# A change to a kernel

A Trainium2 kernel in Tile. Each change is traced through the code before it is run; then its result is given, and at the end why.

## The kernel

This version passes the check below.

~~~python
from contextlib import ExitStack
import concourse.bass as bass
import concourse.tile as tile
from concourse import mybir
from concourse.masks import make_identity
from concourse._compat import with_exitstack
F32 = mybir.dt.float32
F16 = mybir.dt.float16
BF16 = mybir.dt.bfloat16
I32 = mybir.dt.int32
U32 = mybir.dt.uint32
AF = mybir.ActivationFunctionType
ALU = mybir.AluOpType
AX = mybir.AxisListType
P = 128
N_TOK, TOK_D = 32, 300
N_MH, EMB = 20, 64
ROW = EMB + 1
D1, D2, D3 = 1024, 512, 256
PAIR = 2
BLOCK = PAIR * P
ROWS_S = N_MH + 1
GS = 6
GROUPS = 22
GP = GS * ROWS_S
TAIL = P - (GROUPS - 1) * GS
V = {1: 1000, 2: 5000, 3: 10000}
PARTNER = {1: ("oh3", 20), 2: ("oh1", 100), 3: ("oh2", 50)}
NL = {t: -(-(V[t] + PARTNER[t][1]) // P) for t in V}
BATCHES = {3: [2] * 11, 2: [4] * 5 + [2], 1: [8, 8, 6]}
PER_BANK = {3: 1, 2: 2, 1: 8}
G_O4 = TOK_D
G_W = TOK_D + EMB
G_E = G_W + 4
G_COLS = G_E + 6 * EMB
SLOT = {"e1": 0, "e2": 1, "e3": 2, "o1": 3, "o2": 4, "o3": 5}
PLACES = {3: ("e3", "o2"), 2: ("e2", "o1"), 1: ("e1", "o3")}
TOK_GROUP = 4
IDX_TILES = 2
TOKIDX_TILES = 8
def merge(main, side):
    tm = sum(w for w, _ in main) or 1.0
    ts = sum(w for w, _ in side) or 1.0
    i = j = 0
    am = as_ = 0.0
    while i < len(main) or j < len(side):
        if j >= len(side) or (i < len(main) and am / tm <= as_ / ts):
            am += main[i][0]
            main[i][1]()
            i += 1
        else:
            as_ += side[j][0]
            side[j][1]()
            j += 1
@with_exitstack
def kernel_body(
    ctx: ExitStack,
    tc: tile.TileContext,
    idx_tok: bass.AP,
    idx_mh: bass.AP,
    cst: bass.AP,
    off: bass.AP,
    word: bass.AP,
    oh4: bass.AP,
    tab1: bass.AP,
    tab2: bass.AP,
    tab3: bass.AP,
    tabo: bass.AP,
    w1: bass.AP,
    b1: bass.AP,
    w2: bass.AP,
    b2: bass.AP,
    w3: bass.AP,
    b3: bass.AP,
    wd: bass.AP,
    bd: bass.AP,
    out: bass.AP,
):
    nc = tc.nc
    NT = out.shape[0] // P
    issued = {}
    def keep(ins):
        prev = issued.get(ins.ins.engine)
        if prev is not None:
            tc.add_manual_dep(
                ins.ins,
                prev.name,
                mybir.DependencyInfo(mybir.DependencyClass.NoSync, mybir.DependencyReason.DATA),
                reason="issue order",
            )
        issued[ins.ins.engine] = ins.ins
        return ins
    M1, M2 = D1 // P, D2 // P
    const = ctx.enter_context(tc.tile_pool(name="const", bufs=1))
    idxp = ctx.enter_context(tc.tile_pool(name="idx", bufs=2))
    tmpp = ctx.enter_context(tc.tile_pool(name="tmp", bufs=1))
    tokp = ctx.enter_context(tc.tile_pool(name="tok", bufs=5))
    gp = ctx.enter_context(tc.tile_pool(name="g", bufs=4))
    hotp = ctx.enter_context(tc.tile_pool(name="hot", bufs=3))
    cntp = ctx.enter_context(tc.tile_pool(name="cnt", bufs=1))
    ps_c = ctx.enter_context(tc.tile_pool(name="ps_c", bufs=3, space=bass.MemoryType.PSUM))
    ps_s = ctx.enter_context(tc.tile_pool(name="ps_s", bufs=2, space=bass.MemoryType.PSUM))
    ps_t = ctx.enter_context(tc.tile_pool(name="ps_t", bufs=1, space=bass.MemoryType.PSUM))
    ps_h = ctx.enter_context(tc.tile_pool(name="ps_h", bufs=2, space=bass.MemoryType.PSUM))
    chunk_rows = [
        [(0, 128)],
        [(128, 256)],
        [(256, 300), (684, 748)],
        [(300, 428)],
        [(428, 556)],
        [(556, 684)],
    ]
    chunk_k = [sum(b - a for a, b in rows) for rows in chunk_rows]
    NK = len(chunk_rows)
    tok_tiles = {}
    def tok_index(i):
        q = i // TOKIDX_TILES
        if q not in tok_tiles:
            n = min(TOKIDX_TILES, NT - q * TOKIDX_TILES)
            it = idxp.tile([P, TOKIDX_TILES, N_TOK + 1], I32, name="it")
            nc.sync.dma_start(
                out=it[:, :n, :], in_=idx_tok[:, q * TOKIDX_TILES : q * TOKIDX_TILES + n, :]
            )
            tok_tiles[q] = it
        return tok_tiles[q][:, i % TOKIDX_TILES, :].bitcast(U32)
    tok_index(0)
    cst_sb = const.tile([P, 5], F32, name="cst_sb")
    nc.sync.dma_start(out=cst_sb, in_=cst)
    off_sb = const.tile([P, IDX_TILES * 3 * GROUPS], I32, name="off_sb")
    nc.sync.dma_start(out=off_sb, in_=off)
    n_iota = NL[3] * GS
    iota_i = tmpp.tile([P, n_iota], I32, name="iota_i")
    nc.gpsimd.iota(iota_i, pattern=[[1, n_iota]], base=0, channel_multiplier=0)
    iota = const.tile([P, n_iota], F16, name="iota")
    keep(nc.vector.tensor_copy(iota, iota_i))
    ident = const.tile([P, P], F32, name="ident")
    make_identity(nc, ident)
    mh_tiles = {}
    def mh_index(i):
        q = i // IDX_TILES
        if q not in mh_tiles:
            shape = [GP, IDX_TILES, 3, GROUPS]
            raw = tmpp.tile(shape, I32, name="raw")
            nc.sync.dma_start(out=raw, in_=idx_mh[:, q * IDX_TILES : (q + 1) * IDX_TILES])
            v = tmpp.tile(shape, I32, name="v")
            n = IDX_TILES * 3 * GROUPS
            keep(nc.vector.tensor_tensor(
                v.rearrange("p a b c -> p (a b c)"),
                raw.rearrange("p a b c -> p (a b c)"),
                off_sb[:GP],
                ALU.add,
            ))
            hl = tmpp.tile([GP, 2, n], I32, name="hl")
            vf = v.rearrange("p a b c -> p (a b c)")
            keep(nc.vector.tensor_scalar(hl[:, 0, :], vf, P - 1, None, ALU.bitwise_and))
            keep(nc.vector.tensor_scalar(hl[:, 1, :], vf, 7, None, ALU.logical_shift_right))
            hl16 = idxp.tile([GP, 2, n, 2], F16, name="hl16")
            keep(nc.vector.tensor_copy(hl16[:, 0], hl[:, 0, :].unsqueeze(2).to_broadcast([GP, n, 2])))
            keep(nc.vector.tensor_scalar(
                hl16[:, 1],
                hl[:, 1, :].unsqueeze(2).to_broadcast([GP, n, 2]),
                float(GS),
                cst_sb[:GP, 0:1],
                ALU.mult,
                ALU.add,
            ))
            mh_tiles[q] = hl16.rearrange("p k (a b c) e -> p k a b c e", a=IDX_TILES, b=3)
        return mh_tiles[q][:, :, i % IDX_TILES]
    mh_index(0)
    tabs, tabo_sb = {}, const.tile([P, 3, 3, EMB], BF16, name="tabo_sb")
    for t in (3, 2, 1):
        tabs[t] = const.tile([P, NL[t], 3 * ROW], BF16, name=f"tab{t}_sb")
    def split(dst3, src):
        keep(nc.scalar.activation(dst3(0), src, AF.Copy))
        keep(nc.vector.tensor_tensor(src, src, dst3(0), ALU.subtract))
        keep(nc.scalar.activation(dst3(1), src, AF.Copy))
        keep(nc.vector.tensor_tensor(dst3(2), src, dst3(1), ALU.subtract))
    CH = 10
    with tc.tile_pool(name="stage", bufs=4) as stp:
        for t, src in ((3, tab3), (2, tab2), (1, tab1)):
            for c in range(0, NL[t], CH):
                n = min(CH, NL[t] - c)
                st = stp.tile([P, CH, ROW], F32, name="st")
                nc.sync.dma_start(
                    out=st[:, :n, :],
                    in_=src[:, c * ROW : (c + n) * ROW].rearrange("p (c d) -> p c d", d=ROW),
                )
                tb = tabs[t][:, c : c + n, :]
                emb = tb[:, :, 0 : 3 * EMB].rearrange("p c (l d) -> p c l d", d=EMB)
                split(lambda l: emb[:, :, l, :], st[:, :n, 0:EMB])
                split(lambda l: tb[:, :, 3 * EMB + l : 3 * EMB + l + 1], st[:, :n, EMB:ROW])
        st = stp.tile([P, CH, ROW], F32, name="st")
        so = st[:, 0:3, 0:EMB]
        nc.sync.dma_start(out=so, in_=tabo.rearrange("p (t d) -> p t d", d=EMB))
        split(lambda l: tabo_sb[:, :, l, :], so)
    w1_sb = const.tile([P, NK, D1], F32, name="w1_sb")
    for k, rows in enumerate(chunk_rows):
        at = 0
        for a, b in rows:
            nc.sync.dma_start(out=w1_sb[at : at + b - a, k, :], in_=w1[a:b, :])
            at += b - a
    w2_sb = const.tile([P, M1, D2], F32, name="w2_sb")
    nc.sync.dma_start(out=w2_sb, in_=w2.rearrange("(k p) m -> p k m", p=P))
    w3_sb = const.tile([P, M2, D3], F32, name="w3_sb")
    nc.sync.dma_start(out=w3_sb, in_=w3.rearrange("(k p) m -> p k m", p=P))
    wd_sb = const.tile([P, D3], F32, name="wd_sb")
    nc.sync.dma_start(out=wd_sb, in_=wd.to_broadcast([P, D3]))
    b3_sb = const.tile([P, D3], F32, name="b3_sb")
    nc.sync.dma_start(out=b3_sb, in_=b3.to_broadcast([P, D3]))
    b1_sb = const.tile([P, M1], F32, name="b1_sb")
    nc.sync.dma_start(out=b1_sb, in_=b1)
    b2_sb = const.tile([P, M2], F32, name="b2_sb")
    nc.sync.dma_start(out=b2_sb, in_=b2)
    bd_sb = const.tile([P, 1], F32, name="bd_sb")
    nc.sync.dma_start(out=bd_sb, in_=bd.to_broadcast([P, 1]))
    logits = const.tile([P, NT], F32, name="logits")
    hp = ctx.enter_context(tc.tile_pool(name="h", bufs=1))
    gs = {}
    def gather(dst, table, index):
        keep(nc.gpsimd.indirect_dma_start(
            out=dst,
            out_offset=None,
            in_=table,
            in_offset=bass.IndirectOffsetOnAxis(ap=index, axis=0),
        ))
    def token_steps(i):
        g = gp.tile([P, G_COLS], F32, name="g")
        gs[i] = g
        it = tok_index(i)
        state = {}
        def group(q):
            def run():
                rows = tokp.tile([P, TOK_GROUP * TOK_D], F32, name="tok_rows")
                for t in range(TOK_GROUP):
                    j = q * TOK_GROUP + t
                    gather(rows[:, t * TOK_D : (t + 1) * TOK_D], word, it[:, j : j + 1])
                if q == 0:
                    state["acc"] = rows
                    return
                if q == N_TOK // TOK_GROUP - 1:
                    gather(g[:, G_O4 : G_O4 + ROW], oh4, it[:, N_TOK : N_TOK + 1])
                acc = state["acc"]
                keep(nc.vector.tensor_add(acc, acc, rows))
                if q == N_TOK // TOK_GROUP - 1:
                    h = TOK_GROUP * TOK_D // 2
                    keep(nc.vector.tensor_add(acc[:, 0:h], acc[:, 0:h], acc[:, h : 2 * h]))
                    keep(nc.vector.tensor_add(g[:, 0:TOK_D], acc[:, 0:TOK_D], acc[:, TOK_D : 2 * TOK_D]))
            return run
        return [group(q) for q in range(N_TOK // TOK_GROUP)]
    batches = []
    for i in range(NT):
        for t in (3, 2, 1):
            at = 0
            for n in BATCHES[t]:
                batches.append((i, t, at, n))
                at += n
    built = {}
    LEAD = 2
    build_next = [0]
    def build(k):
        i, t, at, n = batches[k]
        ix = mh_index(i)[:, :, t - 1, at : at + n, :]
        hot = hotp.tile([P, 8 * P], BF16, name="hot_h")
        keep(nc.vector.tensor_tensor(
            hot[:GP, : n * P].rearrange("p (g a e) -> p g a e", g=n, e=2),
            iota[:GP, 0:P]
            .rearrange("p (a e) -> p a e", e=2)
            .unsqueeze(1)
            .to_broadcast([GP, n, P // 2, 2]),
            ix[:, 0].unsqueeze(2).to_broadcast([GP, n, P // 2, 2]),
            ALU.is_equal,
        ))
        w = NL[t] * GS
        low = hotp.tile([P, 2 * NL[3] * GS + 12], BF16, name="hot_l")
        keep(nc.vector.tensor_tensor(
            low[:GP, : n * w].rearrange("p (g a e) -> p g a e", g=n, e=2),
            iota[:GP, 0:w]
            .rearrange("p (a e) -> p a e", e=2)
            .unsqueeze(1)
            .to_broadcast([GP, n, w // 2, 2]),
            ix[:, 1].unsqueeze(2).to_broadcast([GP, n, w // 2, 2]),
            ALU.is_equal,
        ))
        built[k] = (hot, low)
    counts = {}
    def count_steps(i, t):
        base = i * sum(len(b) for b in BATCHES.values())
        base += {3: 0, 2: len(BATCHES[3]), 1: len(BATCHES[3]) + len(BATCHES[2])}[t]
        w = NL[t] * GS
        cnt = cntp.tile([P, NL[t], P], BF16, name=f"cnt{t}")
        counts[t] = cnt
        steps = []
        for b, n in enumerate(BATCHES[t]):
            k = base + b
            for c in range(0, n, PER_BANK[t]):
                m = min(PER_BANK[t], n - c)
                def run(k=k, c=c, m=m, first=(c == 0)):
                    if first:
                        while build_next[0] <= min(k + LEAD, len(batches) - 1):
                            build(build_next[0])
                            build_next[0] += 1
                    at = batches[k][2]
                    hot, low = built[k]
                    ps = ps_c.tile([P, 512], F32, name="pc")
                    full = 0
                    for x in range(m):
                        lhs = hot[:, (c + x) * P : (c + x + 1) * P]
                        rhs = low[:, (c + x) * w : (c + x + 1) * w]
                        if at + c + x < GROUPS - 1:
                            keep(nc.tensor.matmul(
                                ps[:, x * w : (x + 1) * w], lhs[:GP], rhs[:GP], start=True, stop=True
                            ))
                            full += 1
                        else:
                            kk = TAIL * ROWS_S
                            keep(nc.tensor.matmul(
                                ps[:, x * w : x * w + NL[t] * TAIL],
                                lhs[:kk],
                                rhs[:kk].rearrange("p (l s) -> p l s", s=GS)[:, :, 0:TAIL],
                                start=True,
                                stop=True,
                            ))
                    s0 = (at + c) * GS
                    if full:
                        keep(nc.scalar.activation(
                            cnt[:, :, s0 : s0 + full * GS].rearrange(
                                "p l (x s) -> p x l s", s=GS
                            ),
                            ps[:, 0 : full * w].rearrange("p (x l s) -> p x l s", x=full, s=GS),
                            AF.Copy,
                        ))
                    if full < m:
                        keep(nc.scalar.activation(
                            cnt[:, :, s0 + full * GS : P],
                            ps[:, full * w : full * w + NL[t] * TAIL].rearrange(
                                "p (l s) -> p l s", s=TAIL
                            ),
                            AF.Copy,
                        ))
                steps.append((m * max(w / 2.4, 28.0), run))
        return steps
    def table_steps(i, t):
        steps = []
        state = {}
        cnt = counts[t]
        def mm(lo):
            def run():
                if lo == 0:
                    state["acc"] = ps_s.tile([P, 512], F32, name="acc")
                keep(nc.tensor.matmul(
                    state["acc"][:, 0 : 3 * ROW],
                    cnt[:, lo, :],
                    tabs[t][:, lo, :],
                    start=(lo == 0),
                    stop=(lo == NL[t] - 1),
                ))
            return run
        def finish():
            acc = state["acc"]
            g = gs[i]
            keep(nc.tensor.matmul(
                acc[:, 3 * ROW : 3 * ROW + 3 * EMB],
                cnt[:, NL[t] - 1, :],
                tabo_sb[:, t - 1].rearrange("p l d -> p (l d)"),
                start=True,
                stop=True,
            ))
            a, b = (SLOT[x] for x in PLACES[t])
            blocks = g[:, G_E:G_COLS].rearrange("p (x d) -> p x d", d=EMB)
            keep(nc.vector.tensor_reduce(
                blocks[:, a : b + 1 : b - a, :],
                acc[:, 0 : 6 * ROW]
                .rearrange("p (x e) -> p x e", x=2)[:, :, 0 : 3 * EMB]
                .rearrange("p x (l d) -> p x d l", d=EMB),
                AX.X,
                ALU.add,
            ))
            keep(nc.vector.tensor_reduce(
                g[:, G_W + t : G_W + t + 1], acc[:, 3 * EMB : 3 * ROW], AX.X, ALU.add
            ))
        for lo in range(NL[t]):
            steps.append((82.0, mm(lo)))
        steps.append((82.0, finish))
        return steps
    def chunk(g, k):
        if k < 2:
            return g[:, k * P : (k + 1) * P]
        if k == 2:
            return g[:, 2 * P : TOK_D + EMB]
        return g[:, G_E + (k - 3) * P : G_E + (k - 2) * P]
    def mlp_steps(j):
        tiles = [gs.pop(j * PAIR + s) for s in range(PAIR)]
        steps = []
        st = {}
        def trans(ks):
            def run():
                if "x" not in st:
                    st["x"] = hp.tile([P, NK, BLOCK], F32, name="x")
                x = st["x"]
                pt = ps_t.tile([P, 512], F32, name="pt")
                for c, k in enumerate(ks):
                    for s, g in enumerate(tiles):
                        at = c * BLOCK + s * P
                        if k == 0:
                            col = j * PAIR + s
                            keep(
                                nc.vector.tensor_reduce(
                                    logits[:, col : col + 1], g[:, G_W : G_W + 4], AX.X, ALU.add
                                )
                            )
                        keep(nc.tensor.transpose(pt[: chunk_k[k], at : at + P], chunk(g, k), ident))
                if ks == (0, 1):
                    keep(nc.scalar.activation(
                        x[:, 0:2, :],
                        pt.rearrange("p (k b) -> p k b", k=2),
                        AF.Copy,
                        scale=1.0 / N_TOK,
                    ))
                    return
                for c, k in enumerate(ks):
                    scale = {
                        2: cst_sb[: chunk_k[2], 1:2],
                        3: 1.0 / N_MH,
                        4: cst_sb[:, 2:3],
                        5: 1.0,
                    }[k]
                    keep(nc.scalar.activation(
                        x[: chunk_k[k], k, :],
                        pt[: chunk_k[k], c * BLOCK : (c + 1) * BLOCK],
                        AF.Copy,
                        scale=scale,
                    ))
            return run
        for ks in ((0, 1), (2, 3), (4, 5)):
            steps.append((4 * 110.0, trans(ks)))
        def layer(src, dst, weights, bias, kks, n_out):
            for m in range(n_out):
                for k, kk in enumerate(kks):
                    def run(m=m, k=k, kk=kk):
                        if dst not in st:
                            st[dst] = hp.tile([P, n_out, BLOCK], F32, name=dst)
                        if k == 0:
                            st["ph"] = ps_h.tile([P, BLOCK], F32, name="ph")
                        keep(nc.tensor.matmul(
                            st["ph"],
                            weights[:kk, k, m * P : (m + 1) * P],
                            st[src][:kk, k, :],
                            start=(k == 0),
                            stop=(k == len(kks) - 1),
                        ))
                        if k == len(kks) - 1:
                            keep(nc.scalar.activation(
                                st[dst][:, m, :], st["ph"], AF.Relu, bias=bias[:, m : m + 1]
                            ))
                    steps.append((440.0, run))
        layer("x", "h1", w1_sb, b1_sb, chunk_k, M1)
        layer("h1", "h2", w2_sb, b2_sb, [P] * M1, M2)
        for s in range(PAIR):
            for k in range(M2):
                def run(s=s, k=k):
                    if k == 0:
                        st["ph"] = ps_h.tile([P, D3], F32, name="ph")
                    keep(nc.tensor.matmul(
                        st["ph"],
                        st["h2"][:, k, s * P : (s + 1) * P],
                        w3_sb[:, k, :],
                        start=(k == 0),
                        stop=(k == M2 - 1),
                    ))
                    if k == M2 - 1:
                        h3 = hp.tile([P, D3], F32, name="h3")
                        keep(nc.vector.tensor_add(h3, st["ph"], b3_sb))
                        t3 = hp.tile([P, D3], F32, name="t3")
                        dot = hp.tile([P, 1], F32, name="dot")
                        keep(nc.vector.scalar_tensor_tensor(
                            t3, h3, 0.0, wd_sb, ALU.max, ALU.mult
                        ))
                        keep(nc.vector.tensor_reduce(dot, t3, AX.X, ALU.add))
                        c = j * PAIR + s
                        keep(nc.vector.tensor_add(logits[:, c : c + 1], logits[:, c : c + 1], dot))
                steps.append((440.0, run))
        return steps
    def cut(steps, n):
        total = sum(w for w, _ in steps)
        parts, acc = [[] for _ in range(n)], 0.0
        for w, f in steps:
            parts[min(int(acc / total * n), n - 1)].append((w, f))
            acc += w
        return parts
    backlog = []
    def phase(main, side, tok):
        mlp = backlog.pop(0) if backlog else []
        seq = []
        merge(
            [(w, lambda w=w, f=f: seq.append((w, f))) for w, f in main],
            [(w, lambda w=w, f=f: seq.append((w, f))) for w, f in side],
        )
        seq2 = []
        merge(
            [(w, lambda w=w, f=f: seq2.append((w, f))) for w, f in seq],
            [(w, lambda w=w, f=f: seq2.append((w, f))) for w, f in mlp],
        )
        merge(seq2, [(1.0, f) for f in tok])
    for i in range(NT + 1):
        side = []
        if i > 0:
            side = table_steps(i - 1, 2) + table_steps(i - 1, 1)
        if i < NT:
            tok = token_steps(i)
            phase(count_steps(i, 3), side, tok[:4])
        else:
            phase([], side, [])
        if i > 0 and i % PAIR == 0:
            backlog.extend(cut(mlp_steps(i // PAIR - 1), 2 * PAIR))
        if i < NT:
            main = count_steps(i, 2) + count_steps(i, 1)
            phase(main, table_steps(i, 3), tok[4:])
    while backlog:
        phase([], [], [])
    po = ps_t.tile([P, 512], F32, name="pt")
    keep(nc.tensor.transpose(po[:NT, 0:P], logits, ident))
    y = hp.tile([NT, P], F32, name="y")
    keep(nc.scalar.activation(y, po[:NT, 0:P], AF.Sigmoid, bias=bd_sb[:NT, :]))
    nc.sync.dma_start(out=out.rearrange("(t p) o -> t (p o)", p=P), in_=y)
def kernel(**inputs):
    import numpy as np
    import concourse.bacc as bacc
    from concourse.bass_utils import run_bass_kernel_spmd
    a = {k: np.asarray(v) for k, v in inputs.items()}
    def w(name):
        return a["L0_rec_" + name]
    batch = a["r_token_idx"].shape[0]
    nt = batch // P
    laid = {}
    tok = np.concatenate([a["r_token_idx"], a["r_oh4_idx"][:, None]], axis=1)
    laid["idx_tok"] = tok.reshape(nt, P, N_TOK + 1).transpose(1, 0, 2)
    groups = []
    for t in (1, 2, 3):
        x = np.concatenate([a[f"r_mh{t}_idx"], a[f"r_{PARTNER[t][0]}_idx"][:, None]], axis=1)
        x = x.reshape(nt, P, ROWS_S)
        x = np.concatenate([x, np.zeros((nt, GROUPS * GS - P, ROWS_S), x.dtype)], axis=1)
        groups.append(x.reshape(nt, GROUPS, GP))
    laid["idx_mh"] = np.stack(groups, axis=1).transpose(3, 0, 1, 2)
    p = np.arange(P)
    cst = np.zeros((P, 5), np.float32)
    cst[:, 0] = p // ROWS_S
    cst[:, 1] = np.where(p < TOK_D - 2 * P, 1.0 / N_TOK, 1.0)
    cst[:, 2] = np.where(p < EMB, 1.0 / N_MH, 1.0)
    laid["cst"] = cst
    off = np.stack([np.where(p % ROWS_S == N_MH, V[t], 0) for t in (1, 2, 3)], axis=1)
    off = np.broadcast_to(off[:, None, :, None], (P, IDX_TILES, 3, GROUPS))
    laid["off"] = off.reshape(P, -1).astype(np.int32)
    laid["word_emb"] = w("word_emb")
    laid["oh4"] = np.concatenate([w("emb_oh4"), w("wide_oh4")], axis=1)
    ohs = []
    for t in (1, 2, 3):
        name, n = PARTNER[t]
        x = np.zeros((NL[t] * P, ROW), np.float32)
        x[: V[t], :EMB] = w(f"emb_mh{t}")
        x[: V[t], EMB:] = w(f"wide_mh{t}")
        x[V[t] : V[t] + n, EMB:] = w(f"wide_{name}")
        laid[f"tab{t}"] = x.reshape(NL[t], P, ROW).transpose(1, 0, 2).reshape(P, NL[t] * ROW)
        o = np.zeros((P, EMB), np.float32)
        at = V[t] % P
        o[at : at + n] = w(f"emb_{name}")
        ohs.append(o)
    laid["tabo"] = np.concatenate(ohs, axis=1)
    laid["W1"], laid["b1"] = w("W1"), w("b1").reshape(-1, P).T
    laid["W2"], laid["b2"] = w("W2"), w("b2").reshape(-1, P).T
    laid["W3"], laid["b3"] = w("W3"), w("b3").reshape(1, -1)
    laid["Wd"] = w("Wd").reshape(1, -1)
    laid["bd"] = w("bd").reshape(1, 1)
    nc = bacc.Bacc("TRN2", target_bir_lowering=False, num_devices=1)
    arrays, args = {}, []
    for name, x in laid.items():
        x = np.ascontiguousarray(x)
        arrays[f"in_{name}_dram"] = x
        args.append(
            nc.dram_tensor(
                f"in_{name}_dram", x.shape, mybir.dt.from_np(x.dtype), kind="ExternalInput"
            ).ap()
        )
    args.append(nc.dram_tensor("out_0_dram", (batch, 1), F32, kind="ExternalOutput").ap())
    with tile.TileContext(nc) as tc:
        kernel_body(tc, *args)
    r = run_bass_kernel_spmd(nc, [arrays], core_ids=[0])
    return r.results[0]["out_0_dram"]
~~~

## The check

Each version is built for the chip and then run in the instruction-level simulator with its race detector on. The run must end, and the outputs must be finite and agree with the reference within bounds. A version can fail by a data race, a semaphore race, a deadlock, NaN or inf, wrong values, a read of memory that it has not written, or a refusal by the build. The simulator fills memory that was never written with NaN and refuses most reads of bytes that still belong to an earlier tile. Tile gives a tile its slot at its first write; tiles of one tag take their slots in the order in which the code first writes them, while other ready work may be reordered; a deadlock over slots is found when the kernel is built.

## Change 1, to the kernel above

~~~diff
--- before.py
+++ after.py
@@ -27,17 +27,21 @@
 V = {1: 1000, 2: 5000, 3: 10000}
 PARTNER = {1: ("oh3", 20), 2: ("oh1", 100), 3: ("oh2", 50)}
 NL = {t: -(-(V[t] + PARTNER[t][1]) // P) for t in V}
-BATCHES = {3: [2] * 11, 2: [4] * 5 + [2], 1: [8, 8, 6]}
-PER_BANK = {3: 1, 2: 2, 1: 8}
+BATCHES = {3: [2] * 11, 2: [4] * 5 + [2], 1: [6, 6, 6, 4]}
+PER_BANK = {3: 1, 2: 2, 1: 6}
 G_O4 = TOK_D
-G_W = TOK_D + EMB
-G_E = G_W + 4
-G_COLS = G_E + 6 * EMB
+G_E = G_O4 + ROW
+G_COLS = G_E + 6 * ROW
 SLOT = {"e1": 0, "e2": 1, "e3": 2, "o1": 3, "o2": 4, "o3": 5}
+WIDE_IN_FRONT = ("mh1", "mh3", "oh2")
 PLACES = {3: ("e3", "o2"), 2: ("e2", "o1"), 1: ("e1", "o3")}
 TOK_GROUP = 4
+SP_EVERY, SP_FIRST = 7, 5
+SP_GROUP = 4
 IDX_TILES = 2
 TOKIDX_TILES = 8
+def special_tiles(nt):
+    return list(range(SP_FIRST, nt, SP_EVERY))
 def merge(main, side):
     tm = sum(w for w, _ in main) or 1.0
     ts = sum(w for w, _ in side) or 1.0
@@ -58,10 +62,13 @@
     tc: tile.TileContext,
     idx_tok: bass.AP,
     idx_mh: bass.AP,
+    idx_sp: bass.AP,
     cst: bass.AP,
     off: bass.AP,
     word: bass.AP,
     oh4: bass.AP,
+    mh3: bass.AP,
+    oh2: bass.AP,
     tab1: bass.AP,
     tab2: bass.AP,
     tab3: bass.AP,
@@ -97,11 +104,12 @@
     tokp = ctx.enter_context(tc.tile_pool(name="tok", bufs=5))
     gp = ctx.enter_context(tc.tile_pool(name="g", bufs=4))
     hotp = ctx.enter_context(tc.tile_pool(name="hot", bufs=3))
+    hp = ctx.enter_context(tc.tile_pool(name="h", bufs=1))
+    spp = ctx.enter_context(tc.tile_pool(name="sp", bufs=3))
     cntp = ctx.enter_context(tc.tile_pool(name="cnt", bufs=1))
     ps_c = ctx.enter_context(tc.tile_pool(name="ps_c", bufs=3, space=bass.MemoryType.PSUM))
     ps_s = ctx.enter_context(tc.tile_pool(name="ps_s", bufs=2, space=bass.MemoryType.PSUM))
-    ps_t = ctx.enter_context(tc.tile_pool(name="ps_t", bufs=1, space=bass.MemoryType.PSUM))
-    ps_h = ctx.enter_context(tc.tile_pool(name="ps_h", bufs=2, space=bass.MemoryType.PSUM))
+    ps_h = ctx.enter_context(tc.tile_pool(name="ps_h", bufs=3, space=bass.MemoryType.PSUM))
     chunk_rows = [
         [(0, 128)],
         [(128, 256)],
@@ -123,13 +131,16 @@
             )
             tok_tiles[q] = it
         return tok_tiles[q][:, i % TOKIDX_TILES, :].bitcast(U32)
+    special = special_tiles(NT)
     tok_index(0)
+    isp_i = const.tile([P, max(len(special), 1), N_MH + 1], I32, name="isp_i")
+    isp_sb = isp_i.bitcast(U32)
     cst_sb = const.tile([P, 5], F32, name="cst_sb")
     nc.sync.dma_start(out=cst_sb, in_=cst)
     off_sb = const.tile([P, IDX_TILES * 3 * GROUPS], I32, name="off_sb")
     nc.sync.dma_start(out=off_sb, in_=off)
     n_iota = NL[3] * GS
-    iota_i = tmpp.tile([P, n_iota], I32, name="iota_i")
+    iota_i = gp.tile([P, G_COLS], F32, name="g").bitcast(I32)[:, :n_iota]
     nc.gpsimd.iota(iota_i, pattern=[[1, n_iota]], base=0, channel_multiplier=0)
     iota = const.tile([P, n_iota], F16, name="iota")
     keep(nc.vector.tensor_copy(iota, iota_i))
@@ -167,54 +178,74 @@
             mh_tiles[q] = hl16.rearrange("p k (a b c) e -> p k a b c e", a=IDX_TILES, b=3)
         return mh_tiles[q][:, :, i % IDX_TILES]
     mh_index(0)
-    tabs, tabo_sb = {}, const.tile([P, 3, 3, EMB], BF16, name="tabo_sb")
+    tabs, tabo_sb = {}, const.tile([P, 3, 3, ROW], BF16, name="tabo_sb")
     for t in (3, 2, 1):
         tabs[t] = const.tile([P, NL[t], 3 * ROW], BF16, name=f"tab{t}_sb")
-    def split(dst3, src):
-        keep(nc.scalar.activation(dst3(0), src, AF.Copy))
-        keep(nc.vector.tensor_tensor(src, src, dst3(0), ALU.subtract))
-        keep(nc.scalar.activation(dst3(1), src, AF.Copy))
-        keep(nc.vector.tensor_tensor(dst3(2), src, dst3(1), ALU.subtract))
-    CH = 10
-    with tc.tile_pool(name="stage", bufs=4) as stp:
-        for t, src in ((3, tab3), (2, tab2), (1, tab1)):
-            for c in range(0, NL[t], CH):
-                n = min(CH, NL[t] - c)
-                st = stp.tile([P, CH, ROW], F32, name="st")
-                nc.sync.dma_start(
-                    out=st[:, :n, :],
-                    in_=src[:, c * ROW : (c + n) * ROW].rearrange("p (c d) -> p c d", d=ROW),
-                )
-                tb = tabs[t][:, c : c + n, :]
-                emb = tb[:, :, 0 : 3 * EMB].rearrange("p c (l d) -> p c l d", d=EMB)
-                split(lambda l: emb[:, :, l, :], st[:, :n, 0:EMB])
-                split(lambda l: tb[:, :, 3 * EMB + l : 3 * EMB + l + 1], st[:, :n, EMB:ROW])
-        st = stp.tile([P, CH, ROW], F32, name="st")
-        so = st[:, 0:3, 0:EMB]
-        nc.sync.dma_start(out=so, in_=tabo.rearrange("p (t d) -> p t d", d=EMB))
-        split(lambda l: tabo_sb[:, :, l, :], so)
+    def split_steps():
+        stages = [("h1", M1), ("x", NK), ("h2", M2)]
+        runs = []
+        for t, src in ((3, tab3), (2, tab2), (1, tab1), (0, tabo)):
+            c, end = 0, NL[t] if t else 3
+            while c < end:
+                n = min(stages[len(runs) % 3][1] * BLOCK // ROW, end - c)
+                parts = (tabs[t] if t else tabo_sb.rearrange("p t l d -> p t (l d)"))[:, c : c + n, :]
+                runs.append((parts.rearrange("p c (l d) -> p c l d", d=ROW), src, c, n))
+                c += n
+        staged = {}
+        def load(k):
+            if k >= len(runs):
+                return
+            _, src, c, n = runs[k]
+            name, cols = stages[k % 3]
+            st = hp.tile([P, cols, BLOCK], F32, name=name).rearrange("p a b -> p (a b)")
+            nc.sync.dma_start(out=st[:, : n * ROW], in_=src[:, c * ROW : (c + n) * ROW])
+            staged[k] = st[:, : n * ROW].rearrange("p (c d) -> p c d", d=ROW)
+        def step(k):
+            def run():
+                if k < len(runs):
+                    keep(nc.scalar.activation(runs[k][0][:, :, 0, :], staged[k], AF.Copy))
+                if k > 0:
+                    prev = runs[k - 1][0]
+                    keep(nc.scalar.activation(prev[:, :, 1, :], staged[k - 1], AF.Copy))
+                if k < len(runs):
+                    keep(
+                        nc.vector.tensor_tensor(
+                            staged[k], staged[k], runs[k][0][:, :, 0, :], ALU.subtract
+                        )
+                    )
+                if k > 0:
+                    keep(
+                        nc.vector.tensor_tensor(
+                            prev[:, :, 2, :], staged[k - 1], prev[:, :, 1, :], ALU.subtract
+                        )
+                    )
+                    load(k + 2)
+            return run
+        for k in range(3):
+            load(k)
+        return [(1.0, step(k)) for k in range(len(runs) + 1)]
     w1_sb = const.tile([P, NK, D1], F32, name="w1_sb")
-    for k, rows in enumerate(chunk_rows):
-        at = 0
-        for a, b in rows:
-            nc.sync.dma_start(out=w1_sb[at : at + b - a, k, :], in_=w1[a:b, :])
-            at += b - a
     w2_sb = const.tile([P, M1, D2], F32, name="w2_sb")
-    nc.sync.dma_start(out=w2_sb, in_=w2.rearrange("(k p) m -> p k m", p=P))
     w3_sb = const.tile([P, M2, D3], F32, name="w3_sb")
-    nc.sync.dma_start(out=w3_sb, in_=w3.rearrange("(k p) m -> p k m", p=P))
     wd_sb = const.tile([P, D3], F32, name="wd_sb")
-    nc.sync.dma_start(out=wd_sb, in_=wd.to_broadcast([P, D3]))
     b3_sb = const.tile([P, D3], F32, name="b3_sb")
-    nc.sync.dma_start(out=b3_sb, in_=b3.to_broadcast([P, D3]))
     b1_sb = const.tile([P, M1], F32, name="b1_sb")
-    nc.sync.dma_start(out=b1_sb, in_=b1)
     b2_sb = const.tile([P, M2], F32, name="b2_sb")
-    nc.sync.dma_start(out=b2_sb, in_=b2)
     bd_sb = const.tile([P, 1], F32, name="bd_sb")
-    nc.sync.dma_start(out=bd_sb, in_=bd.to_broadcast([P, 1]))
+    def load_weights():
+        for k, rows in enumerate(chunk_rows):
+            at = 0
+            for a, b in rows:
+                keep(nc.scalar.dma_start(out=w1_sb[at : at + b - a, k, :], in_=w1[a:b, :]))
+                at += b - a
+        keep(nc.scalar.dma_start(out=w2_sb, in_=w2.rearrange("(k p) m -> p k m", p=P)))
+        keep(nc.scalar.dma_start(out=w3_sb, in_=w3.rearrange("(k p) m -> p k m", p=P)))
+        keep(nc.scalar.dma_start(out=wd_sb, in_=wd.to_broadcast([P, D3])))
+        keep(nc.scalar.dma_start(out=b3_sb, in_=b3.to_broadcast([P, D3])))
+        keep(nc.scalar.dma_start(out=b1_sb, in_=b1))
+        keep(nc.scalar.dma_start(out=b2_sb, in_=b2))
+        keep(nc.scalar.dma_start(out=bd_sb, in_=bd.to_broadcast([P, 1])))
     logits = const.tile([P, NT], F32, name="logits")
-    hp = ctx.enter_context(tc.tile_pool(name="h", bufs=1))
     gs = {}
     def gather(dst, table, index):
         keep(nc.gpsimd.indirect_dma_start(
@@ -224,8 +255,7 @@
             in_offset=bass.IndirectOffsetOnAxis(ap=index, axis=0),
         ))
     def token_steps(i):
-        g = gp.tile([P, G_COLS], F32, name="g")
-        gs[i] = g
+        g = gs[i]
         it = tok_index(i)
         state = {}
         def group(q):
@@ -247,9 +277,35 @@
                     keep(nc.vector.tensor_add(g[:, 0:TOK_D], acc[:, 0:TOK_D], acc[:, TOK_D : 2 * TOK_D]))
             return run
         return [group(q) for q in range(N_TOK // TOK_GROUP)]
-    batches = []
+    def special_steps(n, i):
+        state = {}
+        def block(name):
+            at = G_E + SLOT[name] * ROW
+            return gs[i][:, at : at + ROW]
+        def group(q):
+            def run():
+                rows = spp.tile([P, SP_GROUP * ROW], F32, name="sp_rows")
+                for t in range(SP_GROUP):
+                    j = q * SP_GROUP + t
+                    gather(rows[:, t * ROW : (t + 1) * ROW], mh3, isp_sb[:, n, j : j + 1])
+                if q == 0:
+                    state["acc"] = rows
+                    return
+                acc = state["acc"]
+                keep(nc.vector.tensor_add(acc, acc, rows))
+                if q == N_MH // SP_GROUP - 1:
+                    gather(block("o2"), oh2, isp_sb[:, n, N_MH : N_MH + 1])
+                    h = 2 * ROW
+                    keep(nc.vector.tensor_add(acc[:, 0:h], acc[:, 0:h], acc[:, h : 2 * h]))
+                    keep(nc.vector.tensor_add(block("e3"), acc[:, 0:ROW], acc[:, ROW:h]))
+            return run
+        return [group(q) for q in range(N_MH // SP_GROUP)]
+    batches, base_of = [], {}
     for i in range(NT):
         for t in (3, 2, 1):
+            if t == 3 and i in special:
+                continue
+            base_of[i, t] = len(batches)
             at = 0
             for n in BATCHES[t]:
                 batches.append((i, t, at, n))
@@ -260,7 +316,7 @@
     def build(k):
         i, t, at, n = batches[k]
         ix = mh_index(i)[:, :, t - 1, at : at + n, :]
-        hot = hotp.tile([P, 8 * P], BF16, name="hot_h")
+        hot = hotp.tile([P, 6 * P], BF16, name="hot_h")
         keep(nc.vector.tensor_tensor(
             hot[:GP, : n * P].rearrange("p (g a e) -> p g a e", g=n, e=2),
             iota[:GP, 0:P]
@@ -284,8 +340,7 @@
         built[k] = (hot, low)
     counts = {}
     def count_steps(i, t):
-        base = i * sum(len(b) for b in BATCHES.values())
-        base += {3: 0, 2: len(BATCHES[3]), 1: len(BATCHES[3]) + len(BATCHES[2])}[t]
+        base = base_of[i, t]
         w = NL[t] * GS
         cnt = cntp.tile([P, NL[t], P], BF16, name=f"cnt{t}")
         counts[t] = cnt
@@ -359,25 +414,22 @@
             acc = state["acc"]
             g = gs[i]
             keep(nc.tensor.matmul(
-                acc[:, 3 * ROW : 3 * ROW + 3 * EMB],
+                acc[:, 3 * ROW : 6 * ROW],
                 cnt[:, NL[t] - 1, :],
                 tabo_sb[:, t - 1].rearrange("p l d -> p (l d)"),
                 start=True,
                 stop=True,
             ))
             a, b = (SLOT[x] for x in PLACES[t])
-            blocks = g[:, G_E:G_COLS].rearrange("p (x d) -> p x d", d=EMB)
-            keep(nc.vector.tensor_reduce(
-                blocks[:, a : b + 1 : b - a, :],
-                acc[:, 0 : 6 * ROW]
-                .rearrange("p (x e) -> p x e", x=2)[:, :, 0 : 3 * EMB]
-                .rearrange("p x (l d) -> p x d l", d=EMB),
-                AX.X,
-                ALU.add,
-            ))
-            keep(nc.vector.tensor_reduce(
-                g[:, G_W + t : G_W + t + 1], acc[:, 3 * EMB : 3 * ROW], AX.X, ALU.add
-            ))
+            blocks = g[:, G_E:G_COLS].rearrange("p (x d) -> p x d", d=ROW)
+            keep(
+                nc.vector.tensor_reduce(
+                    blocks[:, a : b + 1 : b - a, :],
+                    acc[:, 0 : 6 * ROW].rearrange("p (x l d) -> p x d l", x=2, l=3),
+                    AX.X,
+                    ALU.add,
+                )
+            )
         for lo in range(NL[t]):
             steps.append((82.0, mm(lo)))
         steps.append((82.0, finish))
@@ -387,7 +439,8 @@
             return g[:, k * P : (k + 1) * P]
         if k == 2:
             return g[:, 2 * P : TOK_D + EMB]
-        return g[:, G_E + (k - 3) * P : G_E + (k - 2) * P]
+        at = G_E + (k - 3) * 2 * ROW + 1
+        return g[:, at : at + 2 * EMB]
     def mlp_steps(j):
         tiles = [gs.pop(j * PAIR + s) for s in range(PAIR)]
         steps = []
@@ -397,17 +450,25 @@
                 if "x" not in st:
                     st["x"] = hp.tile([P, NK, BLOCK], F32, name="x")
                 x = st["x"]
-                pt = ps_t.tile([P, 512], F32, name="pt")
+                pt = ps_h.tile([P, 512], F32, name="ph")
                 for c, k in enumerate(ks):
                     for s, g in enumerate(tiles):
                         at = c * BLOCK + s * P
                         if k == 0:
                             col = j * PAIR + s
+                            col = logits[:, j * PAIR + s : j * PAIR + s + 1]
+                            at = G_E - 1
                             keep(
                                 nc.vector.tensor_reduce(
-                                    logits[:, col : col + 1], g[:, G_W : G_W + 4], AX.X, ALU.add
+                                    col,
+                                    g[:, at : at + 6 * ROW].rearrange(
+                                        "p (c d) -> p c d", d=2 * ROW
+                                    )[:, :, 0:2],
+                                    AX.XY,
+                                    ALU.add,
                                 )
                             )
+                            keep(nc.vector.tensor_add(col, col, g[:, G_COLS - 1 : G_COLS]))
                         keep(nc.tensor.transpose(pt[: chunk_k[k], at : at + P], chunk(g, k), ident))
                 if ks == (0, 1):
                     keep(nc.scalar.activation(
@@ -440,7 +501,7 @@
                         if dst not in st:
                             st[dst] = hp.tile([P, n_out, BLOCK], F32, name=dst)
                         if k == 0:
-                            st["ph"] = ps_h.tile([P, BLOCK], F32, name="ph")
+                            st["ph"] = ps_h.tile([P, 512], F32, name="ph")[:, 0:BLOCK]
                         keep(nc.tensor.matmul(
                             st["ph"],
                             weights[:kk, k, m * P : (m + 1) * P],
@@ -459,7 +520,7 @@
             for k in range(M2):
                 def run(s=s, k=k):
                     if k == 0:
-                        st["ph"] = ps_h.tile([P, D3], F32, name="ph")
+                        st["ph"] = ps_h.tile([P, 512], F32, name="ph")[:, 0:D3]
                     keep(nc.tensor.matmul(
                         st["ph"],
                         st["h2"][:, k, s * P : (s + 1) * P],
@@ -501,23 +562,42 @@
             [(w, lambda w=w, f=f: seq2.append((w, f))) for w, f in mlp],
         )
         merge(seq2, [(1.0, f) for f in tok])
+    extra = [[] for _ in range(NT + 1)]
+    for n, i in enumerate(special):
+        steps = special_steps(n, i)
+        for q, f in enumerate(steps):
+            extra[i - len(steps) + 1 + q].append(f)
+    tok, ramp = [], [4, 3, 3, 3, 3]
+    def take():
+        n = ramp.pop(0) if ramp else N_TOK // TOK_GROUP // 2
+        head = tok[:n]
+        del tok[:n]
+        return head
     for i in range(NT + 1):
-        side = []
+        main, side = [], []
         if i > 0:
             side = table_steps(i - 1, 2) + table_steps(i - 1, 1)
         if i < NT:
-            tok = token_steps(i)
-            phase(count_steps(i, 3), side, tok[:4])
-        else:
-            phase([], side, [])
+            if i not in special:
+                main = count_steps(i, 3)
+            gs[i] = gp.tile([P, G_COLS], F32, name="g")
+        if i == 0:
+            side = split_steps()
+            nc.sync.dma_start(out=isp_i, in_=idx_sp)
+        if i < NT:
+            tok += token_steps(i)
+        phase(main, side, take())
+        if i == 1:
+            load_weights()
         if i > 0 and i % PAIR == 0:
             backlog.extend(cut(mlp_steps(i // PAIR - 1), 2 * PAIR))
         if i < NT:
             main = count_steps(i, 2) + count_steps(i, 1)
-            phase(main, table_steps(i, 3), tok[4:])
+            side = [] if i in special else table_steps(i, 3)
+            phase(main, side, take() + extra[i])
     while backlog:
         phase([], [], [])
-    po = ps_t.tile([P, 512], F32, name="pt")
+    po = ps_h.tile([P, 512], F32, name="ph")
     keep(nc.tensor.transpose(po[:NT, 0:P], logits, ident))
     y = hp.tile([NT, P], F32, name="y")
     keep(nc.scalar.activation(y, po[:NT, 0:P], AF.Sigmoid, bias=bd_sb[:NT, :]))
@@ -541,6 +621,9 @@
         x = np.concatenate([x, np.zeros((nt, GROUPS * GS - P, ROWS_S), x.dtype)], axis=1)
         groups.append(x.reshape(nt, GROUPS, GP))
     laid["idx_mh"] = np.stack(groups, axis=1).transpose(3, 0, 1, 2)
+    sp = np.concatenate([a["r_mh3_idx"], a["r_oh2_idx"][:, None]], axis=1)
+    sp = sp.reshape(nt, P, N_MH + 1)[special_tiles(nt) or [0]]
+    laid["idx_sp"] = sp.transpose(1, 0, 2)
     p = np.arange(P)
     cst = np.zeros((P, 5), np.float32)
     cst[:, 0] = p // ROWS_S
@@ -551,18 +634,20 @@
     off = np.broadcast_to(off[:, None, :, None], (P, IDX_TILES, 3, GROUPS))
     laid["off"] = off.reshape(P, -1).astype(np.int32)
     laid["word_emb"] = w("word_emb")
-    laid["oh4"] = np.concatenate([w("emb_oh4"), w("wide_oh4")], axis=1)
+    def rows(name):
+        x = [w("emb_" + name), w("wide_" + name)]
+        return np.concatenate(x[::-1] if name in WIDE_IN_FRONT else x, axis=1)
+    laid["oh4"] = rows("oh4")
+    laid["mh3"] = rows("mh3")
+    laid["oh2"] = rows("oh2")
     ohs = []
     for t in (1, 2, 3):
+        x = np.zeros((NL[t] * P, ROW), np.float32)
+        x[: V[t]] = rows(f"mh{t}")
+        laid[f"tab{t}"] = x.reshape(NL[t], P, ROW).transpose(1, 0, 2).reshape(P, NL[t] * ROW)
         name, n = PARTNER[t]
-        x = np.zeros((NL[t] * P, ROW), np.float32)
-        x[: V[t], :EMB] = w(f"emb_mh{t}")
-        x[: V[t], EMB:] = w(f"wide_mh{t}")
-        x[V[t] : V[t] + n, EMB:] = w(f"wide_{name}")
-        laid[f"tab{t}"] = x.reshape(NL[t], P, ROW).transpose(1, 0, 2).reshape(P, NL[t] * ROW)
-        o = np.zeros((P, EMB), np.float32)
-        at = V[t] % P
-        o[at : at + n] = w(f"emb_{name}")
+        o = np.zeros((P, ROW), np.float32)
+        o[V[t] % P : V[t] % P + n] = rows(name)
         ohs.append(o)
     laid["tabo"] = np.concatenate(ohs, axis=1)
     laid["W1"], laid["b1"] = w("W1"), w("b1").reshape(-1, P).T
~~~

### Trace

1. The diff hunk by hunk.
   - Constants: t=1 batches become `[6, 6, 6, 4]`, `PER_BANK[1]` is 6, `G_E = G_O4 + ROW`, `G_COLS = G_E + 6 * ROW`; `special_tiles` is new.
   - Arguments: `idx_sp`, `mh3`, `oh2`.
   - Pools: `hp` opens early, `spp` is new (3 slots), `ps_t` goes, `ps_h` has 3 slots.
   - `isp_i` is new; `iota_i` moves to a tile of tag `g`.
   - Table split: the `stage` pool is replaced by `split_steps` on tags `h1`, `x`, `h2`; `tabo_sb` rows become `ROW` wide.
   - Weight loads move to `load_weights` on the scalar queue.
   - `g` is created in the main loop; `special_steps` gathers for special tiles; `base_of` replaces the base arithmetic; `hot_h` shrinks.
   - `finish` is one reduction; `chunk` has new offsets; `trans` uses tag `ph` and a new wide sum.
   - Main loop: `extra`, `ramp`, `take`. Host: row layouts and `idx_sp`.

2. Does the host argument order match? `laid` holds idx_tok, idx_mh, idx_sp, cst, off, word_emb, oh4, mh3, oh2, tab1 onward, the order of the signature. `idx_sp` is [P, number of specials, 21], as is `isp_i`; an empty list gives one row on both sides. Matches.

3. Space in SBUF, in bytes per partition. `NL` is 8, 40, 79. The weights and biases take 47156, the tabs 127*390 = 49530, `tabo_sb` 1170, iota, ident, off and cst 2008: 99864. The idx pool takes 4224, tmp 2112, tok 24000, g 4*3020 = 12080, hot 3*(1536+1920) = 10368, h 20996, sp 3120, cnt 32512. The total is 209276, plus 84 per special tile and 4*NT for logits. The Trainium skill's SBUF page leaves about 208 KiB, 212992. `po[:NT]` limits NT to 128, which means 18 specials: 1512 + 512, total 211300. Rounding to 32 bytes adds some 300. It fits. PSUM is 3 + 2 + 3 = 8 banks, exactly full.

4. Split staging, by hand. Capacities are 2048//65 = 31, 1536//65 = 23, 1024//65 = 15. The runs are 31, 23, 15, 10 for t=3, then 23, 15, 2 for t=2, then 8, then 3 for tabo: nine runs, tags h1, x, h2 in rotation. Step 1 ends with `load(k + 2)` = load(3), tag h1, after run 0's last read, `prev[:, :, 2, :]`. Step 6 makes load(8); step 9 finishes run 8. The scalar engine issues hi1 before mid0, and mid0 needs only sub0 of the previous step, so no cycle forms. All ten steps are in phase 1 of i=0, before `table_steps(0, 3)` reads `tabs`. Closed.

5. The counts. t=1's last batch has at=18, n=4: three full groups and tail 21, and `ps` is used to 3*48 + 16. A full batch takes 288 of 512 columns. `hot_h` with 6*128 columns holds n=6; `low` for t=2 takes 4*240 = 960, exactly the tile. `base_of` is filled for every pair that `count_steps` is called with. Three live hot tiles (k to k+2) fit three slots, since batch k-1's matmuls are already issued.

6. Partner rows. 1000, 5000 and 10000 leave 104, 8 and 16 in the last row group, and 124, 108 and 66 are below 128, so `tabo` covers all partner rows. `finish` writes columns 195 to 390 with `start=True`. The PSUM page states that this clears bits, not data, so the finished sum in 0 to 195 stays. The reduction reads [2, 65, 3], writes slots (2,4), (1,3), (0,5). Closed.

7. The `g` layout. The wide columns sit at G_E-1 (oh4), G_E, G_E+129, +130, +259, +260 and G_COLS-1. The view with `d=2 * ROW` from G_E-1 and `[:, :, 0:2]` takes the first six; the extra add takes the last. `chunk` starts at G_E+1, +131, +261: the embedding pairs. Right.

8. Token order with `ramp`. Takes are 4, 3 (i=0), 3, 3 (i=1), 3, 4 (i=2), then 4 each. Tile 0's last group and tile 1's first two run in phase 1 of i=1; tile 1's last three run in phase 1 of i=2. The MLP of pair 0 is appended after that phase. In steady state the odd tile finishes in the first phase of the next i, before its pair's MLP; the last `take()` at i=NT removes the remaining four. `g` is complete before its transposes.

9. Special tiles. For i=5 the five groups are in `extra[1]` to `extra[5]`; only the last touches `gs[5]`, created at i=5. It writes e3 and o2, the two blocks that the skipped t=3 would have written. `isp_i` is loaded at i=0. An accumulator and two row tiles fit three slots.

10. `load_weights` runs after phase 1 of i=1, before the first MLP part in phase 2 of i=2. The destinations are const tiles with no earlier user, so no wait for their data or slots blocks the scalar queue.

11. `trans` with `ks == (0, 1)`. The loop sets `at = c * BLOCK + s * P`: 0, 128, 256, 384 are intended. Inside `if k == 0:` the new line `at = G_E - 1` assigns the same name. Is it restored before the transpose? The block goes on with the reduction and the add into `col`; then follows `nc.tensor.transpose(pt[: chunk_k[k], at : at + P], chunk(g, k), ident)`. No assignment lies between. G_E is 300 + 65 = 365, so `at` is 364 there.
   - k=0, s=0: writes `pt[:, 364:492]`.
   - k=0, s=1: writes `pt[:, 364:492]` again.
   - k=1, s=0: `at` = 256, writes 256 to 384.
   - k=1, s=1: writes 384 to 512.
   
   The written columns are 256 to 512. Columns 0 to 256 of `pt` get no write.

12. Who reads them? `if ks == (0, 1):` copies `pt.rearrange("p (k b) -> p k b", k=2)`, all 512 columns, into `x[:, 0:2, :]`. Could older data make this finite? This is the first tile of tag `ph`, in a pool whose banks no other code uses, so those bytes were never written. For later pairs the slot holds an earlier `ph` tile's bytes, which are refused as well. The transposed token columns 0 to 127 would be lost in any case. The fault is met on every schedule.

13. The remaining places: (2, 3) and (4, 5) skip the `k == 0` block, so `at` is right. `po` writes and reads `[:NT, 0:P]`. The layers use `[:, 0:BLOCK]` and `[:, 0:D3]`, written whole by matmuls.

14. Weighing. Only the overwritten `at` remains, and it is certain. The first thing met is the scalar engine's copy reading 256 columns of PSUM that no instruction wrote. NaN from the simulator's fill would be the consequence of that read, so the forecast is a read of unwritten memory, with NaN as the next nearest name for the same event.

Verdict before the run: it reads memory that it has not written, or goes out of bounds (chance of passing: 2 in 100).

### Result

The version read memory that it had not written, or went out of bounds.

~~~text
RuntimeError: Attempt to read data for psum tensor ph_1330 (id: 104) accessed memory that's partially uninitialized
~~~

## Trying a fix

Step 11 found it: the message's `ph_1330` is likely the first `ph` tile of `trans((0, 1))`, where `at = G_E - 1` (364) displaces both `k == 0` transposes and leaves columns 0 to 256 unwritten. The repair must keep the wide column's offset out of the transposes' `at`.

~~~diff
--- before.py
+++ after.py
@@ -458,9 +458,9 @@
                             col = j * PAIR + s
                             col = logits[:, j * PAIR + s : j * PAIR + s + 1]
-                            at = G_E - 1
+                            wide = G_E - 1
                             keep(
                                 nc.vector.tensor_reduce(
                                     col,
-                                    g[:, at : at + 6 * ROW].rearrange(
+                                    g[:, wide : wide + 6 * ROW].rearrange(
                                         "p (c d) -> p c d", d=2 * ROW
                                     )[:, :, 0:2],
~~~

With the wide offset under its own name, the four transposes write 0, 128, 256 and 384 onward, so all 512 columns are filled before the copy. The view still runs from 364 to 754 of 755 columns, and no space or slot count changes. What remains is a second fault in the later MLP, the special tiles or the `ph` rotation, which the first one could have hidden; steps 6 to 9 make that unlikely. Chance of passing: 88 in 100.

The patched version passed the check.

The run confirms that the renamed offset cures the fault, and that the `ph` rotation and the split also pass this check, as do the special tiles if the checked batch holds at least six tiles, a size that is not printed; the patched version was not run on a chip. It adds no order and gives up no part of the change. The same block also rebinds `col`, but nothing after the block reads that name; the `(2, 3)` and `(4, 5)` calls skip the block.

## Why change 1 failed

The rule is the check's own: no read of memory that was never written. The copy through `pt.rearrange("p (k b) -> p k b", k=2)` takes the whole bank, so the four transposes together have to cover it. In the first kernel they did, because the `k == 0` block sliced `g[:, G_W : G_W + 4]` directly and nothing reassigned `at` before the transpose.

The values on a chip would be wrong too (not run): the code loses the first 128 token columns of both tiles, and the Trainium skill's PSUM page says that data persists from one kernel to the next, so whatever the bank held would enter `x`.

The trace in hindsight. The forecast before the first run was right. Step 11 decided it by carrying the offset into the transposes; step 12 named the full-width reader and noted that no earlier `ph` tile could have filled the bank. The recounted totals, 209276 and 211300 bytes, the nine split runs and the seven wide columns agree with the code. Step 3's "some 300" for rounding is an estimate, and the body of `make_identity` is not printed. The failing run did not test the later token order or the special tiles; the patched version ran to the end and passed, which bears out step 8 for the size that the check ran, and step 9 if that size reaches six tiles.

To carry over. When a change adds an assignment, check whether the name already holds a value that later code still reads. Where that value is an offset of a write, recompute the written range against every read of the tile.
